# A change to a kernel

A Trainium2 kernel in Tile for eight cores. Each change is traced through the code before it is run; then its result is given, and at the end why.

## The reference

~~~python
import numpy as np
import jax
import jax.numpy as jnp
def _softmax(x, axis=-1):
    return jax.nn.softmax(x, axis=axis)
def _gelu(x):
    return jax.nn.gelu(x, approximate=True)
def _silu(x):
    return jax.nn.silu(x)
def _sigmoid(x):
    return jax.nn.sigmoid(x)
def _layernorm(x, axis=-1, eps=1e-05):
    m = jnp.mean(x, axis=axis, keepdims=True)
    v = jnp.var(x, axis=axis, keepdims=True)
    return (x - m) / jnp.sqrt(v + eps)
def _scatter_add(tgt, idx, src, axis=0):
    return tgt.at[idx].add(src)
def _segment_sum(src, seg, n):
    return jax.ops.segment_sum(src, seg, n)
kernel_name = 'mk_adj_resnorm_d1_adj_r2_5a28fe'
def setup_float32(seed: int=0):
    np.random.seed(seed)
    _w = jnp.asarray
    def _rec_inputs():
        import jax
        import jax.numpy as jnp
        _gk = jax.random.key(0)
        x = 7.22e-05 + 1 * jax.random.normal(jax.random.fold_in(_gk, 1), (128, 128, 512), jnp.float32)
        _a = jax.random.bernoulli(jax.random.fold_in(_gk, 2), 0.125, (128, 128, 128))
        _a = jnp.logical_or(_a, jnp.swapaxes(_a, -1, -2))
        _a = jnp.logical_or(_a, jnp.eye(128, dtype=bool))
        _af = _a.astype(jnp.float32)
        _af = _af * jax.random.uniform(jax.random.fold_in(_gk, 3), (128, 128, 128), jnp.float32, 0.05, 4.42607)
        adj = _af
        return (x, adj)
    x, adj = _rec_inputs()
    def _L0_gnn_setup():
        import jax, jax.numpy as jnp
        import numpy as np
        NUM_HEADS = 16
        key = jax.random.key(0)
        ks = jax.random.split(key, 7)
        B, N, D = (16, 256, 512)
        return {'x': jax.random.normal(ks[0], (B, N, D), dtype=jnp.float32), 'spatial_encoding': jax.random.normal(ks[1], (B, N, N), dtype=jnp.float32), 'edge_encoding': jax.random.normal(ks[2], (B, N, N), dtype=jnp.float32), 'Wq': jax.random.normal(ks[3], (D, D), dtype=jnp.float32) * D ** (-0.5), 'Wk': jax.random.normal(ks[4], (D, D), dtype=jnp.float32) * D ** (-0.5), 'Wv': jax.random.normal(ks[5], (D, D), dtype=jnp.float32) * D ** (-0.5), 'Wo': jax.random.normal(ks[6], (D, D), dtype=jnp.float32) * D ** (-0.5)}
    _L0_gnn_all = _L0_gnn_setup()
    _L0_gnn_in = {k: v for k, v in _L0_gnn_all.items() if k in ('Wq', 'Wk', 'Wv', 'Wo')}
    del _L0_gnn_all
    return {'x': x, 'adj': adj, 'L0_gnn_Wq': _L0_gnn_in['Wq'], 'L0_gnn_Wk': _L0_gnn_in['Wk'], 'L0_gnn_Wv': _L0_gnn_in['Wv'], 'L0_gnn_Wo': _L0_gnn_in['Wo']}
def reference_float32(x, adj, L0_gnn_Wq, L0_gnn_Wk, L0_gnn_Wv, L0_gnn_Wo):
    import jax
    import jax.numpy as jnp
    def _L0_gnn_ref(x, spatial_encoding, edge_encoding, Wq, Wk, Wv, Wo):
        import jax, jax.numpy as jnp
        import numpy as np
        NUM_HEADS = 16
        B, N, D = x.shape
        H = NUM_HEADS
        hd = D // H
        scale = D ** (-0.5)
        def split_heads(t):
            return t.reshape(B, N, H, hd).transpose(0, 2, 1, 3)
        q = split_heads(x @ Wq.T)
        k = split_heads(x @ Wk.T)
        v = split_heads(x @ Wv.T)
        bias = (spatial_encoding + edge_encoding)[:, None]
        a = jnp.einsum('bhnd,bhmd->bhnm', q, k) * scale + bias
        row_nonzero = jnp.any(a != 0, axis=-1, keepdims=True)
        a = jnp.where(row_nonzero, a, -jnp.inf)
        p = jax.nn.softmax(a, axis=-1)
        p = jnp.where(jnp.isnan(p), 0.0, p)
        o = jnp.einsum('bhnm,bhmd->bhnd', p, v)
        o = o.transpose(0, 2, 1, 3).reshape(B, N, D)
        return o @ Wo.T
    x = _layernorm(x + _L0_gnn_ref(x, adj, adj, L0_gnn_Wq, L0_gnn_Wk, L0_gnn_Wv, L0_gnn_Wo), axis=-1)
    return x
_drawn_inputs = setup_float32
def setup_float32(seed=0):
    import zlib
    import numpy as np
    out = dict(_drawn_inputs(seed))
    spreads = {}
    factors = {}
    for name, (base, spread) in spreads.items():
        noise = np.random.default_rng([zlib.crc32(name.encode()), seed]).standard_normal(out[name].shape)
        drawn = base * np.exp(spread * noise) if base else spread * noise
        out[name] = jnp.asarray(drawn.astype(out[name].dtype))
    for name, factor in factors.items():
        out[name] = (out[name] * factor).astype(out[name].dtype)
    return out
def setup_inputs():
    return {k: jnp.asarray(v).astype(jnp.bfloat16) for k, v in setup_float32(0).items()}
def reference(**inputs):
    out = reference_float32(**{k: v.astype(jnp.float32) for k, v in inputs.items()})
    return jax.tree.map(lambda v: v.astype(jnp.bfloat16), out)
~~~

## The kernel

This version passes the check below.

~~~python
from concourse import mybir, bass
from concourse.masks import make_identity
from concourse.libnrt import PhysicalAddress, get_dma_mask_from_physical, logical_to_physical_core_id
ACT = mybir.ActivationFunctionType
ALU = mybir.AluOpType
BF = mybir.dt.bfloat16
F32 = mybir.dt.float32
POOL, SP = mybir.EngineType.Pool, mybir.EngineType.SP
NB, N, D, H, HD = 16, 128, 512, 16, 32
XG = (1, 1, 2, 4, 8)
BIG = 1e30
def input_shard_spec():
    return {
        "x": (("core_a", "core_b", "hbm"), None, None),
        "adj": (("core_a", "core_b", "hbm"), None, None),
    }
def kernel(tc, ins, outs):
    nc = tc.nc
    out = outs[0]
    recv = nc.dram_tensor("recv_y", [8, NB, N, D], BF)
    with (
        tc.sbuf_pool(name="const", bufs=1) as const,
        tc.sbuf_pool(name="work", bufs=2) as work,
        tc.sbuf_pool(name="small", bufs=3) as small,
        tc.psum_pool(name="ps", bufs=1) as ps,
    ):
        wt = {k: const.tile([128, 4, D], BF, name=f"wt_{k}") for k in ("q", "k", "v", "o")}
        xT = [const.tile([128, 4, n * N], BF, name=f"xT{i}") for i, n in enumerate(XG)]
        x_sb = const.tile([128, NB, D], BF, name="x_sb")
        adj = const.tile([128, NB, N], BF, name="adj")
        xt_of = []
        for i, n in enumerate(XG):
            xt_of += [(xT[i], k) for k in range(n)]
        def load_xt(i):
            b0 = sum(XG[:i])
            nc.sync.dma_start_transpose(xT[i][:], ins["x"][b0:b0 + XG[i]].rearrange("b n d -> (b n) d"))
        def load_wt(k):
            nc.sync.dma_start_transpose(wt[k][:], ins[f"L0_gnn_W{k}"][:, :])
        def load_adj(lo, hi):
            nc.sync.dma_start(out=adj[:, lo:hi, :], in_=ins["adj"][lo:hi].rearrange("b n m -> n b m"))
        def load_x(lo, hi):
            nc.sync.dma_start(out=x_sb[:, lo:hi, :], in_=ins["x"][lo:hi].rearrange("b n d -> n b d"))
        load_xt(0)
        load_wt("q")
        load_wt("k")
        load_adj(0, 4)
        load_wt("v")
        load_xt(1)
        load_xt(2)
        load_wt("o")
        load_xt(3)
        load_x(0, 2)
        load_xt(4)
        load_adj(4, NB)
        load_x(2, NB)
        idf = const.tile([128, 128], F32, name="idf")
        make_identity(nc, idf[:])
        idb = const.tile([128, 128], BF, name="idb")
        nc.vector.tensor_copy(idb[:], idf[:])
        turn = [0]
        def psw(shape, dt, name):
            turn[0] += 1
            return ps.tile(shape, dt, name=name, tag=f"w{turn[0] % 3}")
        v_tiles = [const.tile([128, H, HD + 1], BF, name=f"v{k}") for k in range(2)]
        for v in v_tiles:
            nc.gpsimd.memset(v[:, :, HD:HD + 1], 1.0)
        proj = {}
        def project_qk(b, name):
            xt, i = xt_of[b]
            p = psw([128, 4, N], F32, "pp")
            for c in range(4):
                for dk in range(4):
                    nc.tensor.matmul(p[:, c, :], lhsT=wt[name][:, dk, c * 128:(c + 1) * 128], rhs=xt[:, dk, i * N:(i + 1) * N], start=dk == 0, stop=dk == 3)
            t = proj[name, b] = work.tile([128, 4, N], BF, name=f"{name}T")
            if name == "q":
                nc.scalar.mul(t[:], p[:], 0.5 * D ** -0.5)
            else:
                nc.scalar.copy(t[:], p[:])
        def project_v(b):
            xt, i = xt_of[b]
            p = psw([128, D], F32, "pp")
            for dk in range(4):
                nc.tensor.matmul(p[:], lhsT=xt[:, dk, i * N:(i + 1) * N], rhs=wt["v"][:, dk, :], start=dk == 0, stop=dk == 3)
            nc.scalar.copy(v_tiles[b % 2][:, :, 0:HD], p[:].rearrange("p (h d) -> p h d", h=H))
        mhalf = const.tile([128, 1], F32, name="mhalf")
        nc.gpsimd.memset(mhalf[:], -0.5)
        ys = {}
        def head(s):
            return 4 * (s % 4) + s // 4
        class Batch:
            def __init__(self, b):
                self.b = b
            def scores(self):
                qT, kT = proj["q", self.b], proj["k", self.b]
                self.S = [ps.tile([128, 4, N], F32, name=f"S{j}", tag=f"S{j}") for j in range(4)]
                for c in range(4):
                    for j in range(4):
                        r = slice(32 * j, 32 * j + 32)
                        nc.tensor.matmul(self.S[j][:, c, :], lhsT=qT[r, c, :], rhs=kT[r, c, :], start=True, stop=True, tile_position=(32 * j, 0))
                self.nm = small.tile([128, H], F32, name="nm")
                self.P = work.tile([128, H, N], BF, name="P")
                self.na = [None, None]
            def bias_max(self, lo, hi):
                for s in range(lo, hi):
                    if s % 8 == 0:
                        self.na[s // 8] = work.tile([128, 8, N], F32, name=f"na{s // 8}")
                    nc.vector.tensor_tensor_reduce(out=self.na[s // 8][:, s % 8, :], in0=self.S[s // 4][:, s % 4, :], in1=adj[:, self.b, :], scale=-2.0, scalar=3e38, op0=ALU.add, op1=ALU.min, accum_out=self.nm[:, s:s + 1])
            def shift(self, half, eng=None):
                na = self.na[half]
                (eng or nc.gpsimd).tensor_tensor(na[:], na[:], self.nm[:, 8 * half:8 * half + 8].unsqueeze(2).to_broadcast([128, 8, N]), op=ALU.subtract)
            def expo(self, half):
                nc.scalar.activation(self.P[:, 8 * half:8 * half + 8, :], self.na[half][:], ACT.Exp, scale=-1.0)
            def zero_rows(self):
                self.zb = small.tile([128, H], F32, name="zb")
                nc.gpsimd.tensor_scalar(self.zb[:], self.nm[:], 0.0, BIG, op0=ALU.is_equal, op1=ALU.mult)
            def p_transpose(self, half):
                if half == 0:
                    self.PT = work.tile([128, H, N], BF, name="PT")
                    self.o_sb = work.tile([128, H, HD], BF, name="o_sb")
                    self.po = [None, None]
                p = self.pt = psw([128, 8, N], BF, "ptp")
                for s in range(8):
                    nc.tensor.transpose(p[:, s, :], self.P[:, 8 * half + s, :], idb[:])
            def p_evict(self, half, copy):
                copy(self.PT[:, 8 * half:8 * half + 8, :], self.pt[:])
            def pv(self, half):
                v = v_tiles[self.b % 2]
                po = self.po[half] = psw([128, 8, HD + 1], F32, "po")
                for s in range(8):
                    nc.tensor.matmul(po[:, s, :], lhsT=self.PT[:, 8 * half + s, :], rhs=v[:, head(8 * half + s), :], start=True, stop=True)
            def norm_steps(self, half):
                t = small.tile([128, 8], F32, name="t")
                den = small.tile([128, 8], F32, name="den")
                def test():
                    nc.vector.scalar_tensor_tensor(t[:], self.po[half][:, :, HD], -127.998, self.zb[:, 8 * half:8 * half + 8], op0=ALU.add, op1=ALU.mult)
                def guard():
                    nc.vector.tensor_tensor(den[:], t[:], self.po[half][:, :, HD], op=ALU.max)
                def recip():
                    nc.vector.reciprocal(den[:], den[:])
                def scale():
                    ov = self.o_sb[:].rearrange("p (c j) d -> p j c d", j=4)
                    nc.vector.tensor_tensor(
                        ov[:, 2 * half:2 * half + 2], self.po[half][:, :, 0:HD].rearrange("p (j c) d -> p j c d", j=2),
                        den[:].rearrange("p (j c) -> p j c", j=2).unsqueeze(3).to_broadcast([128, 2, 4, HD]), op=ALU.mult)
                return [test, guard, recip, scale]
            def o_transpose(self):
                pt = self.ot = psw([128, 4, N], BF, "otp")
                of = self.o_sb[:].rearrange("p h d -> p (h d)")
                for c in range(4):
                    nc.tensor.transpose(pt[:, c, :], of[:, c * 128:(c + 1) * 128], idb[:])
            def o_evict(self):
                self.oT = work.tile([128, 4, N], BF, name="oT")
                nc.scalar.copy(self.oT[:], self.ot[:])
            def project_o(self, on_pe):
                self.on_pe = on_pe
                py = self.py = ps.tile([128, D], F32, name="py", tag="py", bufs=1)
                if on_pe:
                    nc.tensor.matmul(py[:], lhsT=idb[:], rhs=x_sb[:, self.b, :], start=True, stop=False)
                for c in range(4):
                    nc.tensor.matmul(py[:], lhsT=self.oT[:, c, :], rhs=wt["o"][:, c, :], start=c == 0 and not on_pe, stop=c == 3)
                self.z = py
            def z_evict(self):
                if not self.on_pe:
                    z = self.z = work.tile([128, D], F32, name="z", bufs=3)
                    nc.scalar.copy(z[:], self.py[:])
            def z_add(self):
                if not self.on_pe:
                    nc.gpsimd.tensor_tensor(self.z[:], self.z[:], x_sb[:, self.b, :], op=ALU.add)
            def stats(self):
                self.st = small.tile([128, 6], F32, name="st")
                nc.vector.bn_stats(self.st[:], self.z[:])
            def aggr(self):
                self.mv = small.tile([128, 2], F32, name="mv")
                nc.vector.bn_aggr(self.mv[:], self.st[:])
            def var_eps(self):
                self.ve = small.tile([128, 1], F32, name="ve")
                nc.vector.tensor_scalar_add(self.ve[:], self.mv[:, 1:2], 1e-5)
            def rstd(self):
                rs = self.rs = small.tile([128, 2], F32, name="rs")
                nc.gpsimd.tensor_tensor(rs[:, 0:1], self.ve[:], mhalf[:], op=ALU.pow)
                nc.gpsimd.tensor_scalar(rs[:, 1:2], self.mv[:, 0:1], -1.0, rs[:, 0:1], op0=ALU.mult, op1=ALU.mult)
            def apply(self):
                y = self.y = const.tile([128, D], BF, name=f"y{self.b}")
                nc.scalar.activation(y[:], self.z[:], ACT.Identity, bias=self.rs[:, 1:2], scale=self.rs[:, 0:1])
                ys[self.b] = y
        def send(cc, bs):
            for arm in tc.SwitchCoreId([POOL, SP], n=256):
                rank = arm.logical % 8
                root = logical_to_physical_core_id(arm.logical - rank, arm.node_id_4)
                if rank == 0:
                    if bs[0] == 0:
                        cc.wait_entry_barrier(synchronizes=[recv[:]])
                    total = sum(bin(get_dma_mask_from_physical(logical_to_physical_core_id(arm.logical + r, arm.node_id_4), root)).count("1") for r in range(1, 8))
                    for b in bs:
                        nc.sync.dma_start(out=out[b], in_=ys[b][:])
                        cc.wait_inc(cc.sems[b], total, acquire=[recv[:, b]])
                        nc.sync.dma_start(
                            out=out[:].rearrange("(r b) n d -> b r (n d)", b=NB)[b, 1:8].rearrange("r (q e) -> q r e", q=16),
                            in_=recv[:, b].rearrange("r n d -> r (n d)")[1:8].rearrange("r (q e) -> q r e", q=16),
                        )
                else:
                    pa = PhysicalAddress.from_phys(root, node_id=arm.node_id_4)
                    mask = get_dma_mask_from_physical(int(arm) % 128, root)
                    for b in bs:
                        cc.remote_dma(recv[rank, b], ys[b][:], remote_sem=cc.sems[b], pid=pa.pnc, routing_id=pa.rid, dma_engine_mask=mask)
        def period(p, cc):
            cur = Batch(p)
            B[p] = cur
            p1 = B.get(p - 1)
            p2 = B.get(p - 2)
            p3 = B.get(p - 3)
            p4 = B.get(p - 4)
            nxt = p + 1 < NB
            cur.scores()
            if p2:
                p2.o_transpose()
            cur.bias_max(0, 4)
            if p1:
                p1.p_transpose(0)
                p1.expo(1)
                p1.p_evict(0, nc.vector.tensor_copy)
            if p2:
                p2.o_evict()
            cur.bias_max(4, 8)
            cur.shift(0)
            if nxt:
                project_qk(p + 1, "q")
            if p1:
                p1.p_transpose(1)
                p1.p_evict(1, nc.scalar.copy)
            if nxt:
                project_qk(p + 1, "k")
            if p4:
                p4.apply()
            if p1:
                p1.pv(0)
                p1.pv(1)
            cur.bias_max(8, NB)
            cur.shift(1)
            cur.zero_rows()
            cur.expo(0)
            if p4:
                send(cc, [p - 4])
            if p2:
                p2.project_o(False)
                p2.z_evict()
                p2.z_add()
            if p3:
                p3.stats()
            n0, n1 = (p1.norm_steps(0), p1.norm_steps(1)) if p1 else ([], [])
            for k in range(4):
                if p1:
                    n0[k]()
                    n1[k]()
                if k == 0 and p3:
                    p3.aggr()
                if k == 1 and p3:
                    p3.var_eps()
            if p3:
                p3.rstd()
            project_v(p)
        def tail(cc):
            p15, p14, p13, p12 = (B[NB - k] for k in range(1, 5))
            p14.o_transpose()
            p14.o_evict()
            p15.p_transpose(0)
            p12.apply()
            p15.expo(1)
            p15.p_evict(0, nc.vector.tensor_copy)
            p14.project_o(True)
            p15.p_transpose(1)
            p15.p_evict(1, nc.scalar.copy)
            p13.stats()
            send(cc, [NB - 4])
            p13.aggr()
            p14.stats()
            p13.var_eps()
            p13.rstd()
            p14.aggr()
            p15.pv(0)
            p15.pv(1)
            p13.apply()
            p14.var_eps()
            p14.rstd()
            send(cc, [NB - 3])
            p14.apply()
            n0, n1 = p15.norm_steps(0), p15.norm_steps(1)
            for k in range(4):
                n0[k]()
                n1[k]()
            send(cc, [NB - 2])
            p15.o_transpose()
            p15.o_evict()
            p15.project_o(True)
            p15.stats()
            p15.aggr()
            p15.var_eps()
            p15.rstd()
            p15.apply()
            send(cc, [NB - 1])
        B = {}
        engines = {mybir.EngineType.PE, mybir.EngineType.DVE, mybir.EngineType.Activation, POOL}
        with tc.manual_schedule(engines=engines):
            project_qk(0, "q")
            project_qk(0, "k")
            for p in range(4):
                period(p, None)
            with tc.collective(replica_groups=[list(range(8))], shared_outs=[recv[:]], sems=NB) as cc:
                for p in range(4, NB):
                    period(p, cc)
                tail(cc)
~~~

## The check

Each version is built for the chip and then run in the instruction-level simulator with its race detector on. The run must end, and the outputs must be finite and agree with the reference within bounds. A version can fail by a data race, a semaphore race, a deadlock, NaN or inf, wrong values, a read of memory that it has not written, or a refusal by the build. The simulator fills memory that was never written with NaN and refuses most reads of bytes that still belong to an earlier tile. Tile gives a tile its slot at its first write; tiles of one tag take their slots in the order in which the code first writes them, while other ready work may be reordered; a deadlock over slots is found when the kernel is built. The race detector takes semaphore waits and drains, with what follows from them, as order. Queue order serves between TensorE's matmuls and transposes, except in the row-tile case below; on another engine it does not order a compute instruction's write after an earlier compute instruction's read, whatever the distance. It also counts as data races, when nothing orders them, two engines on one PSUM bank and 32-partition quadrant, reads included; two matmuls from different row tiles of one tiling mode into one bank and quadrant; and two Pool instructions in which different Q7 cores both read or both write the same 16 partitions, the cores being counted from each operand's start partition. A wait on an engine's compute instruction covers its earlier compute instructions. Most reads of SBUF or PSUM bytes last written under another tensor's name are refused, padding included.

## Change 1, to the kernel above

~~~diff
--- before.py
+++ after.py
@@ -9,6 +9,7 @@
 NB, N, D, H, HD = 16, 128, 512, 16, 32
 XG = (1, 1, 2, 4, 8)
 BIG = 1e30
+NL = 8
 def input_shard_spec():
     return {
         "x": (("core_a", "core_b", "hbm"), None, None),
@@ -40,16 +41,16 @@
             nc.sync.dma_start(out=adj[:, lo:hi, :], in_=ins["adj"][lo:hi].rearrange("b n m -> n b m"))
         def load_x(lo, hi):
             nc.sync.dma_start(out=x_sb[:, lo:hi, :], in_=ins["x"][lo:hi].rearrange("b n d -> n b d"))
-        load_xt(0)
+        nc.scalar.dma_start(out=x_sb[:, 0:1, :], in_=ins["x"][0:1].rearrange("b n d -> n b d"))
         load_wt("q")
         load_wt("k")
+        load_xt(1)
         load_adj(0, 4)
         load_wt("v")
-        load_xt(1)
         load_xt(2)
         load_wt("o")
         load_xt(3)
-        load_x(0, 2)
+        load_x(1, 2)
         load_xt(4)
         load_adj(4, NB)
         load_x(2, NB)
@@ -105,11 +106,11 @@
                     if s % 8 == 0:
                         self.na[s // 8] = work.tile([128, 8, N], F32, name=f"na{s // 8}")
                     nc.vector.tensor_tensor_reduce(out=self.na[s // 8][:, s % 8, :], in0=self.S[s // 4][:, s % 4, :], in1=adj[:, self.b, :], scale=-2.0, scalar=3e38, op0=ALU.add, op1=ALU.min, accum_out=self.nm[:, s:s + 1])
-            def shift(self, half, eng=None):
-                na = self.na[half]
-                (eng or nc.gpsimd).tensor_tensor(na[:], na[:], self.nm[:, 8 * half:8 * half + 8].unsqueeze(2).to_broadcast([128, 8, N]), op=ALU.subtract)
-            def expo(self, half):
-                nc.scalar.activation(self.P[:, 8 * half:8 * half + 8, :], self.na[half][:], ACT.Exp, scale=-1.0)
+            def shift(self, lo, hi, eng=None):
+                na = self.na[lo // 8][:, lo % 8:lo % 8 + hi - lo, :]
+                (eng or nc.gpsimd).tensor_tensor(na, na, self.nm[:, lo:hi].unsqueeze(2).to_broadcast([128, hi - lo, N]), op=ALU.subtract)
+            def expo(self, lo, hi):
+                nc.scalar.activation(self.P[:, lo:hi, :], self.na[lo // 8][:, lo % 8:lo % 8 + hi - lo, :], ACT.Exp, scale=-1.0)
             def zero_rows(self):
                 self.zb = small.tile([128, H], F32, name="zb")
                 nc.gpsimd.tensor_scalar(self.zb[:], self.nm[:], 0.0, BIG, op0=ALU.is_equal, op1=ALU.mult)
@@ -121,8 +122,8 @@
                 p = self.pt = psw([128, 8, N], BF, "ptp")
                 for s in range(8):
                     nc.tensor.transpose(p[:, s, :], self.P[:, 8 * half + s, :], idb[:])
-            def p_evict(self, half, copy):
-                copy(self.PT[:, 8 * half:8 * half + 8, :], self.pt[:])
+            def p_evict(self, half, copy, lo=0, hi=8):
+                copy(self.PT[:, 8 * half + lo:8 * half + hi, :], self.pt[:, lo:hi, :])
             def pv(self, half):
                 v = v_tiles[self.b % 2]
                 po = self.po[half] = psw([128, 8, HD + 1], F32, "po")
@@ -148,12 +149,16 @@
                 of = self.o_sb[:].rearrange("p h d -> p (h d)")
                 for c in range(4):
                     nc.tensor.transpose(pt[:, c, :], of[:, c * 128:(c + 1) * 128], idb[:])
-            def o_evict(self):
+            def o_evict(self, split=False):
                 self.oT = work.tile([128, 4, N], BF, name="oT")
-                nc.scalar.copy(self.oT[:], self.ot[:])
-            def project_o(self, on_pe):
+                if split:
+                    nc.vector.tensor_copy(self.oT[:, 0:2, :], self.ot[:, 0:2, :])
+                    nc.scalar.copy(self.oT[:, 2:4, :], self.ot[:, 2:4, :])
+                else:
+                    nc.scalar.copy(self.oT[:], self.ot[:])
+            def project_o(self, on_pe, tag="py"):
                 self.on_pe = on_pe
-                py = self.py = ps.tile([128, D], F32, name="py", tag="py", bufs=1)
+                py = self.py = ps.tile([128, D], F32, name="py", tag=tag)
                 if on_pe:
                     nc.tensor.matmul(py[:], lhsT=idb[:], rhs=x_sb[:, self.b, :], start=True, stop=False)
                 for c in range(4):
@@ -183,26 +188,33 @@
                 y = self.y = const.tile([128, D], BF, name=f"y{self.b}")
                 nc.scalar.activation(y[:], self.z[:], ACT.Identity, bias=self.rs[:, 1:2], scale=self.rs[:, 0:1])
                 ys[self.b] = y
+        land = const.tile([128, NL, 7, D], BF, name="land")
+        def landing(b):
+            return recv[1:8, b] if b < NB - NL else land[:, b - (NB - NL)]
         def send(cc, bs):
             for arm in tc.SwitchCoreId([POOL, SP], n=256):
                 rank = arm.logical % 8
                 root = logical_to_physical_core_id(arm.logical - rank, arm.node_id_4)
                 if rank == 0:
                     if bs[0] == 0:
-                        cc.wait_entry_barrier(synchronizes=[recv[:]])
+                        cc.wait_entry_barrier(synchronizes=[recv[:], land[:]])
                     total = sum(bin(get_dma_mask_from_physical(logical_to_physical_core_id(arm.logical + r, arm.node_id_4), root)).count("1") for r in range(1, 8))
                     for b in bs:
                         nc.sync.dma_start(out=out[b], in_=ys[b][:])
-                        cc.wait_inc(cc.sems[b], total, acquire=[recv[:, b]])
-                        nc.sync.dma_start(
-                            out=out[:].rearrange("(r b) n d -> b r (n d)", b=NB)[b, 1:8].rearrange("r (q e) -> q r e", q=16),
-                            in_=recv[:, b].rearrange("r n d -> r (n d)")[1:8].rearrange("r (q e) -> q r e", q=16),
-                        )
+                        cc.wait_inc(cc.sems[b], total, acquire=[landing(b)])
+                        rows = out[:].rearrange("(r b) n d -> b r n d", b=NB)[b, 1:8]
+                        if b < NB - NL:
+                            nc.sync.dma_start(
+                                out=rows.rearrange("r n d -> r (n d)").rearrange("r (q e) -> q r e", q=16),
+                                in_=landing(b).rearrange("r n d -> r (n d)").rearrange("r (q e) -> q r e", q=16),
+                            )
+                        else:
+                            nc.sync.dma_start(out=rows.rearrange("r n d -> n r d"), in_=landing(b))
                 else:
                     pa = PhysicalAddress.from_phys(root, node_id=arm.node_id_4)
                     mask = get_dma_mask_from_physical(int(arm) % 128, root)
                     for b in bs:
-                        cc.remote_dma(recv[rank, b], ys[b][:], remote_sem=cc.sems[b], pid=pa.pnc, routing_id=pa.rid, dma_engine_mask=mask)
+                        cc.remote_dma(recv[rank, b] if b < NB - NL else land[:, b - (NB - NL), rank - 1, :], ys[b][:], remote_sem=cc.sems[b], pid=pa.pnc, routing_id=pa.rid, dma_engine_mask=mask)
         def period(p, cc):
             cur = Batch(p)
             B[p] = cur
@@ -210,19 +222,22 @@
             p2 = B.get(p - 2)
             p3 = B.get(p - 3)
             p4 = B.get(p - 4)
-            nxt = p + 1 < NB
+            nxt = p + 1 < NB and p != 1
             cur.scores()
             if p2:
                 p2.o_transpose()
             cur.bias_max(0, 4)
+            if p == 1:
+                project_qk(p + 1, "q")
+                project_qk(p + 1, "k")
             if p1:
                 p1.p_transpose(0)
-                p1.expo(1)
+                p1.expo(8, 16)
                 p1.p_evict(0, nc.vector.tensor_copy)
             if p2:
                 p2.o_evict()
             cur.bias_max(4, 8)
-            cur.shift(0)
+            cur.shift(0, 8)
             if nxt:
                 project_qk(p + 1, "q")
             if p1:
@@ -236,9 +251,9 @@
                 p1.pv(0)
                 p1.pv(1)
             cur.bias_max(8, NB)
-            cur.shift(1)
+            cur.shift(8, 16)
             cur.zero_rows()
-            cur.expo(0)
+            cur.expo(0, 8)
             if p4:
                 send(cc, [p - 4])
             if p2:
@@ -259,53 +274,95 @@
             if p3:
                 p3.rstd()
             project_v(p)
-        def tail(cc):
-            p15, p14, p13, p12 = (B[NB - k] for k in range(1, 5))
-            p14.o_transpose()
-            p14.o_evict()
-            p15.p_transpose(0)
-            p12.apply()
-            p15.expo(1)
-            p15.p_evict(0, nc.vector.tensor_copy)
-            p14.project_o(True)
-            p15.p_transpose(1)
-            p15.p_evict(1, nc.scalar.copy)
-            p13.stats()
+        def last_period(cc):
+            cur = B[NB - 1] = Batch(NB - 1)
+            p1, p2, p3, p4 = (B[NB - k] for k in range(2, 6))
+            cur.scores()
+            p3.z_add()
+            p4.rstd()
+            p1.p_transpose(0)
+            cur.bias_max(0, 8)
+            p1.expo(8, 16)
+            p2.o_transpose()
+            p1.p_evict(0, nc.scalar.copy)
+            cur.shift(0, 8)
+            project_v(NB - 1)
+            p2.o_evict()
+            p1.p_transpose(1)
+            cur.bias_max(8, 16)
+            p4.apply()
+            cur.shift(8, 12)
+            cur.zero_rows()
+            cur.shift(12, 16, nc.vector)
+            p2.project_o(True)
+            p1.p_evict(1, nc.vector.tensor_copy)
+            cur.expo(0, 8)
+            send(cc, [NB - 5])
+            p1.pv(0)
+            p1.pv(1)
+            p3.stats()
+            cur.expo(8, 16)
+            cur.p_transpose(0)
+            p2.stats()
+            p3.aggr()
+            cur.p_evict(0, nc.vector.tensor_copy)
+            p3.var_eps()
+            p3.rstd()
+            p2.aggr()
+            cur.p_transpose(1)
+            n0, n1 = p1.norm_steps(0), p1.norm_steps(1)
+            n0[0]()
+            n1[0]()
+            p2.var_eps()
+            p2.rstd()
+            n0[1]()
+            n1[1]()
+            n0[2]()
+            n1[2]()
+            n0[3]()
+            n1[3]()
+            cur.p_evict(1, nc.vector.tensor_copy, 0, 4)
+            cur.p_evict(1, nc.scalar.copy, 4, 8)
+            p3.apply()
             send(cc, [NB - 4])
-            p13.aggr()
-            p14.stats()
-            p13.var_eps()
-            p13.rstd()
-            p14.aggr()
-            p15.pv(0)
-            p15.pv(1)
-            p13.apply()
-            p14.var_eps()
-            p14.rstd()
+            cur.pv(0)
+            p1.o_transpose()
+            cur.pv(1)
+            p1.o_evict()
+            p2.apply()
             send(cc, [NB - 3])
-            p14.apply()
-            n0, n1 = p15.norm_steps(0), p15.norm_steps(1)
+            p1.project_o(True, "S0")
+            n0, n1 = cur.norm_steps(0), cur.norm_steps(1)
             for k in range(4):
                 n0[k]()
                 n1[k]()
+            cur.o_transpose()
+            p1.stats()
+            cur.o_evict(True)
+            p1.aggr()
+            p1.var_eps()
+            p1.rstd()
+            cur.project_o(True, "S1")
+            p1.apply()
             send(cc, [NB - 2])
-            p15.o_transpose()
-            p15.o_evict()
-            p15.project_o(True)
-            p15.stats()
-            p15.aggr()
-            p15.var_eps()
-            p15.rstd()
-            p15.apply()
+            cur.stats()
+            cur.aggr()
+            cur.var_eps()
+            cur.rstd()
+            cur.apply()
             send(cc, [NB - 1])
         B = {}
         engines = {mybir.EngineType.PE, mybir.EngineType.DVE, mybir.EngineType.Activation, POOL}
         with tc.manual_schedule(engines=engines):
+            p = psw([128, 4, N], BF, "xtp")
+            for c in range(4):
+                nc.tensor.transpose(p[:, c, :], x_sb[:, 0, c * 128:(c + 1) * 128], idb[:])
+            nc.vector.tensor_copy(xT[0][:], p[:])
             project_qk(0, "q")
             project_qk(0, "k")
             for p in range(4):
                 period(p, None)
-            with tc.collective(replica_groups=[list(range(8))], shared_outs=[recv[:]], sems=NB) as cc:
-                for p in range(4, NB):
+            with tc.collective(replica_groups=[list(range(8))], shared_outs=[recv[:], land[:]], sems=NB) as cc:
+                for p in range(4, NB - 1):
                     period(p, cc)
-                tail(cc)
+                last_period(cc)
~~~

### Trace

**Step 1. Hunks in order.**
- `NL = 8`: a constant.
- Loads: `load_xt(0)` goes. A scalar-queue DMA brings `x_sb[:, 0:1, :]`, `load_xt(1)` moves up, and `load_x(0, 2)` becomes `load_x(1, 2)`.
- `shift` and `expo` take head ranges `lo, hi` on `na` and `P`.
- `p_evict` takes a sub-range of `pt` and `PT`.
- `o_evict` may be split over DVE and ACT. `project_o` takes a PSUM tag.
- `land`: an SBUF tile `[128, 8, 7, 512]` bf16. `send` receives batches 8..15 there.
- `period`: `q`/`k` of batch 2 are projected early in period 1; ranges are renamed.
- `tail` and period 15 become `last_period`.
- Start: PE transposes of `x_sb[:, 0]` fill `xT[0]`. The loop runs to `NB - 1`.

**Step 2. Loads and `xT[0]`.** Is every byte of `xT[0]` written before `project_qk(0)`? `p` is `[128, 4, 128]` bf16, four transposes of `[128, 128]` fill it, and `nc.vector.tensor_copy(xT[0][:], p[:])` copies all of it. `idb` is written by DVE earlier, and `x_sb` batch 0 by the new DMA. Batches 1 and 2..15 come from `load_x(1, 2)` and `load_x(2, NB)`, so no batch is missed.

**Step 3. Space.** `land` adds 8·7·512·2 = 57344 bytes per partition. The constants: `wt`, `xT`, `x_sb` and the `y` tiles at 16384 each, `adj` 4096, about 3 KB of rest. With `land` that is near 130 KB; `work` adds 47104 and `small` under 2 KB. About 179 KB lies well below the roughly 208 KiB that the Trainium skill gives as usable.

**Step 4. Ranges.** `shift(8, 12)` takes `na[1][:, 0:4]`, `shift(12, 16, nc.vector)` takes `na[1][:, 4:8]`, and `nm[:, lo:hi]` follows. `expo(8, 16)` reads both parts. No head is left out. The DVE form reads SBUF only and is legal.

**Step 5. Period 1.** The `w` turns are: xtp 1, q0 2, k0 3, q1 4, k1 5, v0 6, q2 7, k2 8, ptp0 9, ptp1 10, po0 11, po1 12, v1 13. Each tile waits for the one three earlier: q2 on q1, ptp0 on v0, ptp1 on q2, po1 on ptp0, v1 on ptp1. Every such reader stands earlier in its queue. The third `qT` reuses batch 0's slot, whose reader `scores(0)` is past. No cycle arises.

**Step 6. Landing and send.** For b = 8, the remote target `land[:, 0, rank - 1, :]` is `[128, 512]`, like `ys[8]`. For b = 15 the index is 7. The root waits with `acquire=[landing(b)]`, then copies `[128, 7, 512]` to `rows.rearrange("r n d -> n r d")`, the same shape. For b = 0, `recv[1:8, 0]` matches the old slice. `land` is named in `synchronizes` and `shared_outs`. The sends run 0..10 from the periods and 11..15 from `last_period`, each once.

**Step 7. `last_period`, PSUM slots.** The psw order is ptp0(14), otp(13), v15, ptp1(14), po0(14), po1(14), ptp0(15), ptp1(15), po0(15), otp(14), po1(15), otp(15). Among the waits are: ptp1(14) on the ACT evict of ptp0(14), po0(14) on `o_evict` of 13, po1(14) on the v15 copy, ptp0(15) on the DVE evict of ptp1(14), ptp1(15) on the norm steps of 14, otp(14) on the evict of ptp0(15), and otp(15) on the norm of 15. Each reader precedes, in its own queue, anything that needs the later tile. Tags `S0` and `S1` are free after `bias_max` of 15. `py` of 13 follows `z_evict` of 12. No deadlock is found.

**Step 8. Split evictions.** Do DVE and ACT read one bank at once in `o_evict(True)` and the split `p_evict`? Both halves lie in one bank of one tile, and the Trainium skill's PSUM page counts even two reads there as a collision. Tile orders same-bank accesses by two engines within a tensor, so they follow each other.

**Step 9. Batch state entering `last_period`.** `p1, p2, p3, p4 = (B[NB - k] for k in range(2, 6))` gives batches 14, 13, 12, 11. Which steps has each already had? In period 14, `p2` is 12 and `p3` is 11. No hunk changes the lines there: the hunk ending at `if p2:` and the one beginning before `p3.rstd()` keep the same offset. So period 14 runs `p2.project_o(False)`, `p2.z_evict()`, `p2.z_add()` on batch 12, and `p3.stats()` up to `p3.rstd()` on batch 11.

**Step 10. `p4.rstd()`.** Batch 11 gets it a second time. It makes a new `rs` from unchanged `ve` and `mv`, giving the same values. The extra tile in tag `rs` (three slots) takes batch 9's slot(`rs` order 9, 10, 11, 11'), whose `apply` ran in period 13. `apply` then reads the new one. This is only wasteful.

**Step 11. `p3.z_add()`.** Batch 12 gets this a second time too, and it works in place: `nc.gpsimd.tensor_tensor(self.z[:], self.z[:], x_sb[:, self.b, :], op=ALU.add)`. Does a guard skip it? The only guard is `if not self.on_pe`, and batch 12 had `project_o(False)`, so it executes. After period 14, z = o + x; after this, z = o + 2x. `p3.stats()` and `p3.apply()` come later and read this z.

**Step 12. Size of the error.** Does the layernorm hide it? It removes scale, not the mix of o and x. With x of unit spread and o of comparable order, (o + 2x) normalised differs from (o + x) normalised by tenths over all of batch 12, on every core: 8 of 128 batches. That is far beyond bf16 rounding. The values stay finite.

**Step 13. Order of the second add.** Two Pool instructions on the same `z` in place are tracked by Tile as dependent, with equal start partitions and cores. It is no race, only a wrong sum.

**Step 14. Weighing.** Slots, space, landing and bank sharing closed. The doubled residual add for batch 12 is certain on every schedule and nothing earlier is found to stop the run. The forecast is finite but wrong values in batch 12 of each core.

Verdict before the run: it gives wrong values (chance of passing: 4 in 100).

### Result

The version gave wrong values.

~~~text
AssertionError: relative error 4.398780e-02 > 2e-2
assert 0.043987795858142165 < 0.02
~~~

## Trying a fix

Step 11 found this fault: 4.398780e-02 against 2e-2 is the doubled `x_sb` that `p3.z_add()` adds for batch 12. Its call in period 14 must remain the only one. Step 10's `p4.rstd()` is the same slip, harmless in value, and goes too.

~~~diff
--- before.py
+++ after.py
@@ -279,6 +279,4 @@
             p1, p2, p3, p4 = (B[NB - k] for k in range(2, 6))
             cur.scores()
-            p3.z_add()
-            p4.rstd()
             p1.p_transpose(0)
             cur.bias_max(0, 8)
~~~

Batch 12 keeps z = o + x from period 14, and `stats` and `apply` read that. Batch 11 applies with the `rs` of period 14. The `rs` tiles then run 11, 12, 13, 14, 15 over three slots, and batch 14 takes the slot of 11 after `p4.apply()`, which stands earlier. Two Pool instructions fewer add no tile or wait. A second wrong value hidden under the first is the remaining risk, and it looks small. Chance of passing: 93 in 100.

The patched version passed the check.

The run confirms that the fault lay in the two repeated calls, and by the code it is `z_add`'s alone; it was not run on a chip. The patch cures it. The two deletions were not tested apart. "Two Pool instructions fewer" is false: `z_add` issues one and `rstd` two, so three go. "must remain the only one" is too strong: by the code, skipping both calls in period 14 would serve too (not run) and keep their places in `last_period`, which the patch gives up.

## Why change 1 failed

The deciding rule comes from the code: `z_add` writes its sum back over its own input, so it is not idempotent, and each batch projected with `project_o(False)` must reach it once between `z_evict` and `stats`; with `project_o(True)` the PE adds x and `z_add` does nothing. Before the change, batch 12 met it only in period 14, and `period` gives no batch more than one such turn. `rstd` writes a fresh tile from unchanged inputs, so its repeat alters no value. A chip given the failing program would compute the same wrong sum (not run).

The trace in hindsight. The deciding step was 9, which worked out which batch each name held and what period 14 had already done to it; step 11 then found the repeated in-place add. Recounted: `work` is 47104 bytes, `land` 57344, the twelve tiles of step 7 come in the order given, and batch 9's `apply` does run in period 13. The size in step 12 rests on a guess, "o of comparable order", since o's spread is not printed; the result supports "tenths" if the error is norm-wise: one batch in 16 is wrong, which makes it about 0.18 within those batches. Step 8 takes Tile's same-bank ordering as given. The patched version keeps the landing tile, split evictions and early projections, so its pass settles those doubts for the checker, and it shows no second failure hidden behind the first.

To carry over. When a software-pipelined loop's last trip is unrolled by hand, list for each batch the steps that the previous trip already ran, and check that any in-place accumulation such as `z_add` runs exactly as often as that batch's path needs it: here once where `project_o(False)` was used.
